# A change to a kernel

A Trainium2 kernel in Tile for eight cores. Each change is traced through the code before it is run; then its result is given, and at the end why.

## The inputs

From the reference program:

~~~python
kernel_name = 'mk_macaron_d1_jaxref_r8_4f45bb'
~~~

The reference program's inputs, by name, type and shape, before any split over the cores:

~~~text
L0_attn_x: bfloat16 [8, 1024, 128]
L0_attn_time_decay: bfloat16 [128]
L0_attn_time_first: bfloat16 [128]
L0_attn_time_mix_k: bfloat16 [1, 1, 128]
L0_attn_time_mix_v: bfloat16 [1, 1, 128]
L0_attn_time_mix_r: bfloat16 [1, 1, 128]
L0_attn_Wk: bfloat16 [128, 128]
L0_attn_Wv: bfloat16 [128, 128]
L0_attn_Wr: bfloat16 [128, 128]
L0_attn_Wo: bfloat16 [128, 128]
L0_ffn_Wq: bfloat16 [128, 512]
L0_ffn_Wkv: bfloat16 [128, 1024]
L0_ffn_Ws: bfloat16 [128, 8]
L0_ffn_Wo: bfloat16 [8, 64, 128]
L0_ffn_bo: bfloat16 [8, 128]
~~~

## The kernel

This version passes the check below.

~~~python
from concourse import bass, mybir
F32 = mybir.dt.float32
BF = mybir.dt.bfloat16
ACT = mybir.ActivationFunctionType
ALU = mybir.AluOpType
LN_S = 5.545177444479562
def input_shard_spec():
    return {"L0_attn_x": (("core_a", "core_b", "hbm"), None, None)}
class K:
    def __init__(self, tc, ins, outs, pools):
        self.tc, self.nc, self.ins, self.outs = tc, tc.nc, ins, outs
        self.const, self.work, self.big, self.psS, self.psA, self.psO = pools
        self.uid = 0
    def aux(self, shape, dtype=F32):
        self.uid += 1
        return self.psA.tile(list(shape), dtype, name="aux%d" % self.uid, tag="aux")
    def tmp(self, shape, dtype, tag, bufs=2):
        self.uid += 1
        return self.work.tile(list(shape), dtype, name="%s_%d" % (tag, self.uid), tag=tag, bufs=bufs)
    def setup(self):
        nc, ins, const = self.nc, self.ins, self.const
        P, G = "L0_attn_", "L0_ffn_"
        nc.scalar.preload_act_table_set("natural_log_exp_and_others")
        self.x0 = const.tile([128, 4, 2, 128], BF, name="x0")
        xv = ins[P + "x"][0].rearrange("(w p b) c -> p w b c", w=4, b=2)
        nc.sync.dma_start(out=self.x0[:, 0:1], in_=xv[:, 0:1])
        self.wkv = const.tile([128, 1024], BF, name="wkv")
        self.wq = const.tile([128, 512], BF, name="wq")
        self.ws = const.tile([128, 8], BF, name="ws")
        nc.scalar.dma_start(out=self.wq[:], in_=ins[G + "Wq"][:, :])
        nc.sync.dma_start(out=self.x0[:, 1:4], in_=xv[:, 1:4])
        nc.scalar.dma_start(out=self.wkv[:], in_=ins[G + "Wkv"][:, :])
        nc.sync.dma_start(out=self.ws[:], in_=ins[G + "Ws"][:, :])
        self.ident = const.tile([128, 128], BF, name="ident")
        nc.gpsimd.memset(self.ident[:], 0.0)
        nc.gpsimd.affine_select(
            out=self.ident[:], in_=self.ident[:], compare_op=ALU.not_equal, fill=1.0, base=0,
            pattern=[[-1, 128]], channel_multiplier=1)
        self.epsb = const.tile([128, 1], F32, name="epsb")
        nc.gpsimd.memset(self.epsb[:], 1e-5)
        self.tie = const.tile([128, 8, 2], F32, name="tie")
        nc.gpsimd.iota(self.tie[:], pattern=[[-1, 8], [0, 2]], base=0, channel_multiplier=0,
                       allow_small_or_imprecise_dtypes=True)
        nc.gpsimd.tensor_scalar(out=self.tie[:], in0=self.tie[:], scalar1=2.0 ** -21, scalar2=0.0, op0=ALU.mult, op1=ALU.add)
        self.ltri = const.tile([128, 128], BF, name="ltri")
        nc.gpsimd.memset(self.ltri[:], 0.0)
        nc.gpsimd.affine_select(
            out=self.ltri[:], in_=self.ltri[:], compare_op=ALU.is_ge, fill=1.0, base=0,
            pattern=[[-1, 128]], channel_multiplier=1)
        self.ones = const.tile([128, 128], BF, name="ones")
        nc.gpsimd.memset(self.ones[:], 1.0)
        self.iota2 = const.tile([128, 128, 2], BF, name="iota2")
        nc.gpsimd.iota(self.iota2[:], pattern=[[1, 128], [0, 2]], base=0, channel_multiplier=0,
                       allow_small_or_imprecise_dtypes=True)
        self.iotap = const.tile([128, 1], F32, name="iotap")
        nc.gpsimd.iota(self.iotap[:], pattern=[[0, 1]], base=0, channel_multiplier=1,
                       allow_small_or_imprecise_dtypes=True)
        self.vaug = [self.big.tile([128, 8, 8, 65], BF, name="vaug%d" % f) for f in range(2)]
        for v in self.vaug:
            nc.gpsimd.memset(v[:, :, :, 64:65], 1.0)
        self.lnsb = const.tile([128, 1], F32, name="lnsb")
        nc.gpsimd.memset(self.lnsb[:], -LN_S)
        self.xnt2 = self.big.tile([128, 1025], BF, name="xnt2")
        nc.gpsimd.memset(self.xnt2[:, 0:1], 0.0)
        self.aa = self.big.tile([128, 1025], F32, name="aa")
        self.bb = self.big.tile([128, 1025], F32, name="bb")
        nc.gpsimd.memset(self.aa[:, 0:1], 0.0)
        nc.gpsimd.memset(self.bb[:, 0:1], 0.0)
    def setup_m(self):
        nc, const = self.nc, self.const
        wT = const.tile([128, 2, 4, 128], BF, name="wT")
        for a, w in enumerate((self.wq, self.wkv)):
            pt = self.aux((128, 4, 128), BF)
            for hp in range(4):
                nc.tensor.transpose(pt[:, hp, :], w[:, hp * 128:hp * 128 + 128], self.ident[:])
            (nc.scalar.copy if a else nc.vector.tensor_copy)(wT[:, a], pt[:])
        self.M = const.tile([128, 2, 4, 128], BF, name="M")
        pm = self.psS.tile([128, 2, 4, 128], F32, name="pm", tag="S")
        for hp in range(4):
            for hb in range(2):
                s = slice(64 * hb, 64 * hb + 64)
                nc.tensor.matmul(pm[:, hb, hp, :], lhsT=wT[s, 0, hp, :], rhs=wT[s, 1, hp, :], start=True, stop=True)
        nc.scalar.copy(self.M[:], pm[:])
    def setup_late(self):
        nc, ins, const = self.nc, self.ins, self.const
        P, G = "L0_attn_", "L0_ffn_"
        self.wof = const.tile([128, 4, 128], BF, name="wof")
        nc.sync.dma_start(out=self.wof[:], in_=ins[G + "Wo"].rearrange("(a b) d e -> (b d) a e", b=2))
        boB = const.tile([16, 128], BF, name="boB")
        nc.sync.dma_start(out=boB[:], in_=ins[G + "bo"][:, :].unsqueeze(1).to_broadcast([8, 2, 128]))
        self.boblk = const.tile([16, 2, 128], BF, name="boblk")
        m2 = const.tile([16, 8, 2], F32, name="m2")
        nc.gpsimd.memset(m2[:], 0.0)
        nc.gpsimd.affine_select(
            out=m2[:], in_=m2[:], compare_op=ALU.not_equal, fill=1.0, base=0,
            pattern=[[-2, 8], [-1, 2]], channel_multiplier=1)
        sel2 = const.tile([16, 2], F32, name="sel2")
        nc.vector.tensor_reduce(out=sel2[:], in_=m2[:].rearrange("p h i -> p i h"), axis=mybir.AxisListType.X, op=ALU.add)
        for i in range(2):
            nc.gpsimd.tensor_scalar(out=self.boblk[:, i, :], in0=boB[:], scalar1=sel2[:, i:i + 1], scalar2=0.0,
                                    op0=ALU.mult, op1=ALU.add)
        def col(name, ap):
            raw = const.tile([128, 1], BF, name=name + "_b")
            nc.sync.dma_start(out=raw[:], in_=ap)
            t = const.tile([128, 1], F32, name=name)
            nc.gpsimd.tensor_copy(t[:], raw[:])
            return t
        td = col("td", ins[P + "time_decay"].rearrange("(p o) -> p o", o=1))
        self.u = col("tf", ins[P + "time_first"].rearrange("(p o) -> p o", o=1))
        mix = {n: col("mix" + n, ins[P + "time_mix_" + n].rearrange("a b (p o) -> p (a b o)", o=1)) for n in "kvr"}
        self.ew = const.tile([128, 1], F32, name="ew")
        nc.scalar.activation(self.ew[:], td[:], ACT.Exp)
        nc.scalar.activation(self.ew[:], self.ew[:], ACT.Exp, scale=-1.0)
        self.eu = const.tile([128, 1], F32, name="eu")
        nc.scalar.activation(self.eu[:], self.u[:], ACT.Exp)
        self.A, self.B = {}, {}
        pt = self.aux((128, 4, 128), BF)
        for k, (n, nm) in enumerate((("k", "Wk"), ("v", "Wv"), ("r", "Wr"), ("o", "Wo"))):
            raw = const.tile([128, 128], BF, name="raw" + n)
            nc.sync.dma_start(out=raw[:], in_=ins[P + nm][:, :])
            nc.tensor.transpose(pt[:, k, :], raw[:], self.ident[:])
        wt = const.tile([128, 4, 128], BF, name="wt")
        nc.vector.tensor_copy(wt[:], pt[:])
        self.wot = wt[:, 3, :]
        for k, n in enumerate("kvr"):
            om = const.tile([128, 1], F32, name="om" + n)
            nc.gpsimd.tensor_scalar(out=om[:], in0=mix[n][:], scalar1=-1.0, scalar2=1.0, op0=ALU.mult, op1=ALU.add)
            for d, s in ((self.A, mix[n]), (self.B, om)):
                d[n] = const.tile([128, 128], BF, name="AB%s%d" % (n, d is self.A))
                nc.gpsimd.tensor_scalar(out=d[n][:], in0=wt[:, k, :], scalar1=s[:], scalar2=0.0, op0=ALU.mult, op1=ALU.add)
    def layernorm(self, X, xn, w0, w1, engines):
        nc = self.nc
        V = nc.vector
        n = 2 * (w1 - w0)
        st = self.tmp([128, n, 6], F32, "st%d" % n)
        for k in range(n):
            V.bn_stats(st[:, k, :], X[:, w0 + k // 2, k % 2, :])
        sm, df, qq, rs, nb = (self.tmp([128, n], F32, t + str(n)) for t in ("sm", "df", "qq", "rs", "nb"))
        V.tensor_tensor(out=df[:], in0=st[:, :, 1], in1=st[:, :, 4], op=ALU.subtract)
        V.tensor_tensor(out=qq[:], in0=st[:, :, 2], in1=st[:, :, 5], op=ALU.add)
        V.tensor_tensor(out=df[:], in0=df[:], in1=df[:], op=ALU.mult)
        V.scalar_tensor_tensor(out=qq[:], in0=df[:], scalar=32.0, in1=qq[:], op0=ALU.mult, op1=ALU.add)
        nc.scalar.activation(rs[:], qq[:], ACT.Ln, bias=self.epsb[:], scale=1.0 / 128)
        nc.scalar.activation(rs[:], rs[:], ACT.Exp, scale=-0.5)
        V.tensor_tensor(out=sm[:], in0=st[:, :, 1], in1=st[:, :, 4], op=ALU.add)
        V.scalar_tensor_tensor(out=nb[:], in0=sm[:], scalar=-0.5, in1=rs[:], op0=ALU.mult, op1=ALU.mult)
        for k in range(n):
            o, i = xn[:, w0 + k // 2, k % 2, :], X[:, w0 + k // 2, k % 2, :]
            e = engines[k % len(engines)]
            if e == "A":
                nc.scalar.activation(o, i, ACT.Identity, bias=nb[:, k:k + 1], scale=rs[:, k:k + 1])
            else:
                (nc.vector if e == "V" else nc.gpsimd).tensor_scalar(
                    out=o, in0=i, scalar1=rs[:, k:k + 1], scalar2=nb[:, k:k + 1], op0=ALU.mult, op1=ALU.add)
    def transposed(self, xn, w):
        pt = self.aux((128, 2, 128), BF)
        for b in range(2):
            self.nc.tensor.transpose(pt[:, b, :], xn[:, w, b, :], self.ident[:])
        return pt
    def ffn_alloc(self, f):
        big = self.big
        s = type("F", (), {})()
        s.f = f
        s.xn = big.tile([128, 4, 2, 128], BF, name="xn%d" % f)
        s.xnT = big.tile([128, 4, 2, 128], BF, name="xnT%d" % f)
        s.v = self.vaug[f]
        s.scr = [self.nc.dram_tensor("scr%d_%d" % (f, w), [32, 128], BF) for w in range(4)]
        s.wpt, s.posB, s.wB, s.sel, s.G, s.selT, s.O = {}, {}, {}, {}, {}, {}, {}
        return s
    def ffn_tokens(self, s, w, vact):
        nc = self.nc
        V = nc.vector
        pt = self.transposed(s.xn, w)
        V.tensor_copy(s.xnT[:, w], pt[:])
        pl = self.aux((128, 2, 8))
        for b in range(2):
            nc.tensor.matmul(pl[:, b, :], lhsT=s.xnT[:, w, b, :], rhs=self.ws[:], start=True, stop=True)
        l = self.tmp([128, 8, 2], F32, "l")
        V.tensor_tensor(out=l[:], in0=pl[:].rearrange("p i h -> p h i"), in1=self.tie[:], op=ALU.add)
        top = self.tmp([128, 2, 8], F32, "top")
        for b in range(2):
            V.max(top[:, b, :], l[:, :, b])
        mask = self.tmp([128, 8, 2], BF, "mask")
        V.tensor_tensor(out=mask[:], in0=l[:], in1=top[:, :, 2].unsqueeze(1).to_broadcast([128, 8, 2]), op=ALU.is_ge)
        sg = self.tmp([128, 8, 2], F32, "sg")
        nc.scalar.activation(sg[:], l[:], ACT.Exp, scale=-1.0)
        pp = self.aux((128, 8, 2))
        nc.tensor.matmul(pp[:], lhsT=self.ltri[:], rhs=mask[:].rearrange("p h i -> p (h i)"), start=True, stop=False)
        nc.tensor.matmul(pp[:, :, 1], lhsT=self.ones[:], rhs=mask[:, :, 0], start=False, stop=True)
        wp = self.tmp([128, 2, 8, 2], BF, "wp")
        off = self.tmp([128, 8, 2], F32, "off")
        nc.gpsimd.tensor_scalar(out=off[:], in0=mask[:], scalar1=-256.0, scalar2=256.0, op0=ALU.mult, op1=ALU.add)
        V.tensor_tensor(out=wp[:, 1], in0=pp[:], in1=off[:], op=ALU.add)
        s.sel[w] = self.tmp([128, 8, 128, 2], BF, "sel", 2)
        V.tensor_tensor(
            out=s.sel[w][:], in0=self.iota2[:].unsqueeze(1).to_broadcast([128, 8, 128, 2]),
            in1=wp[:, 1].unsqueeze(2).to_broadcast([128, 8, 128, 2]), op=ALU.is_equal)
        V.tensor_scalar(out=sg[:], in0=sg[:], scalar1=1.0, scalar2=None, op0=ALU.add)
        V.reciprocal(sg[:], sg[:])
        V.scalar_tensor_tensor(out=wp[:, 0], in0=sg[:], scalar=0.5, in1=mask[:], op0=ALU.mult, op1=ALU.mult)
        pwt = self.aux((32, 128), BF)
        nc.tensor.transpose(pwt[:], wp[:].rearrange("p a h b -> p (a h b)"), self.ident[:])
        wpt = s.wpt[w] = self.tmp([32, 128], BF, "wpt", 5)
        V.tensor_copy(wpt[:], pwt[:])
        scr = s.scr[w]
        nc.sync.dma_start(out=scr[:, :], in_=wpt[:])
        s.posB[w] = self.tmp([128, 8, 256], BF, "posB", 3)
        nc.sync.dma_start(
            out=s.posB[w][:], in_=scr[16:32, :].rearrange("(o h b) t -> o h (b t)", o=1, h=8).to_broadcast([128, 8, 256]))
        s.wB[w] = self.tmp([128, 4, 256], BF, "wB", 3)
        for hb in range(2):
            nc.sync.dma_start(
                out=s.wB[w][64 * hb:64 * hb + 64],
                in_=scr[0:16, :].rearrange("(o a c b) t -> o c a (b t)", o=1, c=2, b=2)[:, hb].to_broadcast([64, 4, 256]))
        for b in range(2):
            pv = self.aux((128, 8, 64))
            nc.tensor.matmul(pv[:].rearrange("p h d -> p (h d)"), lhsT=s.xnT[:, w, b, :], rhs=self.wkv[:, 512:1024], start=True, stop=True)
            (nc.scalar.copy if vact[b] else V.tensor_copy)(s.v[:, 2 * w + b, :, 0:64], pv[:])
    def ffn_query(self, s, w):
        nc = self.nc
        xns = self.tmp([128, 8, 128], BF, "xns")
        Gs = s.G[w] = self.tmp([128, 8, 128], BF, "G")
        for a in range(2):
            px = self.aux((128, 4, 128))
            for b in range(2):
                nc.tensor.matmul(px[:], lhsT=s.xn[:, w, b, :], rhs=s.sel[w][:, 4 * a:4 * a + 4, :, b], start=(b == 0), stop=(b == 1))
            nc.vector.tensor_copy(xns[:, 4 * a:4 * a + 4], px[:])
        for a in range(2):
            pg = self.aux((128, 4, 128))
            for k in range(4):
                h = 4 * a + k
                nc.tensor.matmul(pg[:, k, :], lhsT=self.M[:, h % 2, h // 2, :], rhs=xns[:, h, :], start=True, stop=True)
            nc.scalar.copy(Gs[:, 4 * a:4 * a + 4], pg[:])
        s.selT[w] = self.tmp([128, 8, 256], BF, "selT")
        nc.vector.tensor_scalar(out=s.selT[w][:], in0=s.posB[w][:], scalar1=self.iotap[:], scalar2=None, op0=ALU.is_equal)
    def ffn_scores(self, s, w, j):
        nc = self.nc
        S = self.psS.tile([128, 2, 512], F32, name="S%d_%d_%d" % (s.f, w, j), tag="S")
        for a in range(2):
            nc.tensor.matmul(S[:, a, :], lhsT=s.xnT[:, j // 2, j % 2, :],
                             rhs=s.G[w][:, 4 * a:4 * a + 4].rearrange("p h t -> p (h t)"), start=True, stop=True)
        Pm = self.tmp([128, 8, 128], BF, "Pm", 3)
        nc.scalar.activation(Pm[:].rearrange("p (a h) t -> p a (h t)", a=2), S[:], ACT.Exp, scale=0.125)
        return Pm
    def ffn_values(self, s, w, j, Pm):
        if j == 0:
            s.O[w] = self.psO.tile([128, 2, 512], F32, name="O%d_%d" % (s.f, w), tag="O")
        for h in range(8):
            self.nc.tensor.matmul(s.O[w][:, h // 4, 65 * (h % 4):65 * (h % 4) + 65], lhsT=Pm[:, h, :], rhs=s.v[:, j, h, :],
                                  start=(j == 0 and h % 4 == 0), stop=(j == 7), skip_group_check=True)
    def ffn_finish(self, s, w, X, xout):
        nc = self.nc
        V = nc.vector
        O = s.O[w][:, :, 0:260].rearrange("p a (h d) -> p a h d", d=65)
        rc = self.tmp([128, 2, 4], F32, "rc")
        V.reciprocal(rc[:], O[:, :, :, 64])
        on = self.tmp([128, 2, 4, 64], BF, "on")
        V.tensor_tensor(out=on[:], in0=O[:, :, :, 0:64], in1=rc[:].unsqueeze(3).to_broadcast([128, 2, 4, 64]), op=ALU.mult)
        oT = self.tmp([128, 4, 256], BF, "oT")
        for a in range(2):
            pc = self.aux((128, 2, 256))
            for k in range(2):
                for hb in range(2):
                    h = 4 * a + 2 * k + hb
                    nc.tensor.matmul(pc[64 * hb:64 * hb + 64, k, :], lhsT=on[:, a, 2 * k + hb, :], rhs=s.selT[w][:, h, :], start=True, stop=True)
            V.tensor_tensor(out=oT[:, 2 * a:2 * a + 2], in0=pc[:], in1=s.wB[w][:, 2 * a:2 * a + 2], op=ALU.mult)
        py = self.aux((128, 2, 128))
        nc.tensor.matmul(py[:], lhsT=s.wpt[w][0:16, :], rhs=self.boblk[:], start=True, stop=False, skip_group_check=True)
        for b in range(2):
            for hp in range(4):
                nc.tensor.matmul(py[:, b, :], lhsT=oT[:, hp, 128 * b:128 * b + 128], rhs=self.wof[:, hp, :],
                                 start=False, stop=(hp == 3), skip_group_check=True)
        V.tensor_tensor(out=xout[:, w], in0=py[:], in1=X[:, w], op=ALU.add)
    def ffn_attention(self, s, X, xout, after):
        steps = [(w, j) for w in range(4) for j in range(8)]
        self.ffn_query(s, 0)
        Pm = {steps[0]: self.ffn_scores(s, 0, 0)}
        for k, (w, j) in enumerate(steps):
            if j == 2 and w + 1 < 4:
                self.ffn_query(s, w + 1)
            if k + 1 < len(steps):
                Pm[steps[k + 1]] = self.ffn_scores(s, *steps[k + 1])
            self.ffn_values(s, w, j, Pm.pop((w, j)))
            if j == 7:
                self.ffn_finish(s, w, X, xout)
                after(w)
    def rwkv(self, X, xn, xout, w):
        nc = self.nc
        V = nc.vector
        N = 256
        t0 = 256 * w
        xt = self.xnt2
        pt = self.transposed(xn, w)
        V.tensor_copy(xt[:, 1 + t0:1 + t0 + N].rearrange("c (p b) -> c b p", b=2), pt[:])
        pk, pr = self.aux((128, 2, N)), self.aux((128, N))
        for n, o in (("k", pk[:, 0, :]), ("v", pk[:, 1, :]), ("r", pr[:])):
            nc.tensor.matmul(o, lhsT=self.A[n][:], rhs=xt[:, 1 + t0:1 + t0 + N], start=True, stop=False)
            nc.tensor.matmul(o, lhsT=self.B[n][:], rhs=xt[:, t0:t0 + N], start=False, stop=True)
        E, Gk, er, Ev, Gv, den, num = (self.tmp([128, N], F32, t) for t in ("E", "Gk", "er", "Ev", "Gv", "den", "num"))
        nc.scalar.activation(E[:], pk[:, 0, :], ACT.Exp)
        V.tensor_tensor(out=Ev[:], in0=E[:], in1=pk[:, 1, :], op=ALU.mult)
        nc.scalar.activation(Gk[:], pk[:, 0, :], ACT.Exp, bias=self.u[:])
        nc.scalar.activation(er[:], pr[:], ACT.Exp, scale=-1.0)
        aa, bb = self.aa, self.bb
        for acc, d in ((bb, E), (aa, Ev)):
            V.tensor_tensor_scan(out=acc[:, 1 + t0:1 + t0 + N], data0=self.ew[:].to_broadcast([128, N]), data1=d[:],
                                 initial=acc[:, t0:t0 + 1] if w else 0.0, op0=ALU.mult, op1=ALU.add)
        nc.gpsimd.tensor_scalar(out=Gv[:], in0=Ev[:], scalar1=self.eu[:], scalar2=0.0, op0=ALU.mult, op1=ALU.add)
        nc.gpsimd.tensor_tensor(out=den[:], in0=Gk[:], in1=bb[:, t0:t0 + N], op=ALU.add)
        V.scalar_tensor_tensor(out=den[:], in0=er[:], scalar=1.0, in1=den[:], op0=ALU.add, op1=ALU.mult)
        nc.scalar.activation(den[:], den[:], ACT.Ln, scale=2.0 ** -8)
        nc.scalar.activation(den[:], den[:], ACT.Exp, scale=-1.0, bias=self.lnsb[:])
        nc.gpsimd.tensor_tensor(out=num[:], in0=Gv[:], in1=aa[:, t0:t0 + N], op=ALU.add)
        rw = self.tmp([128, N], BF, "rw")
        V.tensor_tensor(out=rw[:], in0=num[:], in1=den[:], op=ALU.mult)
        po = self.aux((128, 2, 128))
        rwv = rw[:].rearrange("c (p b) -> c b p", b=2)
        for b in range(2):
            nc.tensor.matmul(po[:, b, :], lhsT=rwv[:, b, :], rhs=self.wot, start=True, stop=True)
        V.tensor_tensor(out=xout[:, w], in0=po[:], in1=X[:, w], op=ALU.add)
    def run(self):
        nc, tc, big = self.nc, self.tc, self.big
        self.setup()
        shape = [128, 4, 2, 128]
        x1, x2 = big.tile(shape, F32, name="x1"), big.tile(shape, F32, name="x2")
        x3 = big.tile(shape, BF, name="x3")
        xnr = big.tile(shape, BF, name="xnr")
        f0, f1 = self.ffn_alloc(0), self.ffn_alloc(1)
        self.layernorm(self.x0, f0.xn, 0, 1, "VA")
        self.ffn_tokens(f0, 0, (1, 1))
        self.layernorm(self.x0, f0.xn, 1, 4, "VAPVAP")
        self.setup_m()
        for w in range(1, 4):
            self.ffn_tokens(f0, w, (1, 0))
        self.setup_late()
        def time_mix(w):
            self.layernorm(x1, xnr, w, w + 1, "P")
            self.rwkv(x1, xnr, x2, w)
            self.layernorm(x2, f1.xn, w, w + 1, "P")
            self.ffn_tokens(f1, w, (1, 0))
        self.ffn_attention(f0, self.x0, x1, lambda w: time_mix(w) if w < 3 else None)
        time_mix(3)
        every = big.tile([128, 4, 8, 256], BF, name="every")
        out = self.outs[0]
        with tc.collective(replica_groups=[list(range(8))], shared_outs=[every[:]], sems=4) as cc:
            def send(w):
                cc.remote_dma_broadcast_einops(every[:, w], x3[:, w].rearrange("p b c -> p (b c)"), remote_sem=cc.sems[w],
                                               repeat="R p f -> S p R f")
                cc.wait_inc(cc.sems[w], 16, acquire=[every[:, w]])
                ov = out.rearrange("r (w p b) c -> p w r (b c)", w=4, b=2)
                nc.sync.dma_start(out=ov[:, w], in_=every[:, w])
            self.ffn_attention(f1, x2, x3, send)
def kernel(tc, ins, outs):
    with (
        tc.sbuf_pool(name="const", bufs=1) as const,
        tc.sbuf_pool(name="work", bufs=1) as work,
        tc.sbuf_pool(name="big", bufs=1) as big,
        tc.psum_pool(name="psS", bufs=2) as psS,
        tc.psum_pool(name="psA", bufs=2) as psA,
        tc.psum_pool(name="psO", bufs=1) as psO,
    ):
        K(tc, ins, outs, (const, work, big, psS, psA, psO)).run()
~~~

## The check

Each version is built for the chip and then run in the instruction-level simulator with its race detector on. The run must end, and the outputs must be finite and agree with the reference within bounds. A version can fail by a data race, a semaphore race, a deadlock, NaN or inf, wrong values, a read of memory that it has not written, or a refusal by the build. The simulator fills memory that was never written with NaN and refuses most reads of bytes that still belong to an earlier tile. Tile gives a tile its slot at its first write; tiles of one tag take their slots in the order in which the code first writes them, while other ready work may be reordered; a deadlock over slots is found when the kernel is built. The race detector takes semaphore waits and drains, with what follows from them, as order. Queue order serves between TensorE's matmuls and transposes, except in the row-tile case below; on another engine it does not order a compute instruction's write after an earlier compute instruction's read, whatever the distance. It also counts as data races, when nothing orders them, two engines on one PSUM bank and 32-partition quadrant, reads included; two matmuls from different row tiles of one tiling mode into one bank and quadrant; and two Pool instructions in which different Q7 cores both read or both write the same 16 partitions, the cores being counted from each operand's start partition. A wait on an engine's compute instruction covers its earlier compute instructions. Most reads of SBUF or PSUM bytes last written under another tensor's name are refused, padding included.

## Change 1, to the kernel above

~~~diff
--- before.py
+++ after.py
@@ -11,26 +11,37 @@
         self.tc, self.nc, self.ins, self.outs = tc, tc.nc, ins, outs
         self.const, self.work, self.big, self.psS, self.psA, self.psO = pools
         self.uid = 0
+        self.now = self.act = 0.0
+        self.active = []
     def aux(self, shape, dtype=F32):
         self.uid += 1
         return self.psA.tile(list(shape), dtype, name="aux%d" % self.uid, tag="aux")
     def tmp(self, shape, dtype, tag, bufs=2):
         self.uid += 1
         return self.work.tile(list(shape), dtype, name="%s_%d" % (tag, self.uid), tag=tag, bufs=bufs)
+    def mm(self, out, **kw):
+        n = 1
+        for d in kw["rhs"].shape[1:]:
+            n *= d
+        self.now += max(n / 2100.0, 0.03)
+        self.nc.tensor.matmul(out, **kw)
+    def tp(self, *a):
+        self.now += 0.06
+        self.nc.tensor.transpose(*a)
     def setup(self):
         nc, ins, const = self.nc, self.ins, self.const
         P, G = "L0_attn_", "L0_ffn_"
-        nc.scalar.preload_act_table_set("natural_log_exp_and_others")
         self.x0 = const.tile([128, 4, 2, 128], BF, name="x0")
         xv = ins[P + "x"][0].rearrange("(w p b) c -> p w b c", w=4, b=2)
         nc.sync.dma_start(out=self.x0[:, 0:1], in_=xv[:, 0:1])
+        nc.sync.dma_start(out=self.x0[:, 1:4], in_=xv[:, 1:4])
         self.wkv = const.tile([128, 1024], BF, name="wkv")
         self.wq = const.tile([128, 512], BF, name="wq")
         self.ws = const.tile([128, 8], BF, name="ws")
+        nc.scalar.dma_start(out=self.ws[:], in_=ins[G + "Ws"][:, :])
         nc.scalar.dma_start(out=self.wq[:], in_=ins[G + "Wq"][:, :])
-        nc.sync.dma_start(out=self.x0[:, 1:4], in_=xv[:, 1:4])
-        nc.scalar.dma_start(out=self.wkv[:], in_=ins[G + "Wkv"][:, :])
-        nc.sync.dma_start(out=self.ws[:], in_=ins[G + "Ws"][:, :])
+        nc.scalar.dma_start(out=self.wkv[:, 0:512], in_=ins[G + "Wkv"][:, 0:512])
+        nc.scalar.preload_act_table_set("natural_log_exp_and_others")
         self.ident = const.tile([128, 128], BF, name="ident")
         nc.gpsimd.memset(self.ident[:], 0.0)
         nc.gpsimd.affine_select(
@@ -70,20 +81,23 @@
         nc, const = self.nc, self.const
         wT = const.tile([128, 2, 4, 128], BF, name="wT")
         for a, w in enumerate((self.wq, self.wkv)):
-            pt = self.aux((128, 4, 128), BF)
+            pt = self.psS.tile([128, 4, 128], BF, name="pwT%d" % a, tag="S")
             for hp in range(4):
-                nc.tensor.transpose(pt[:, hp, :], w[:, hp * 128:hp * 128 + 128], self.ident[:])
-            (nc.scalar.copy if a else nc.vector.tensor_copy)(wT[:, a], pt[:])
+                self.tp(pt[:, hp, :], w[:, hp * 128:hp * 128 + 128], self.ident[:])
+            nc.scalar.copy(wT[:, a], pt[:])
+            yield 0.5
         self.M = const.tile([128, 2, 4, 128], BF, name="M")
-        pm = self.psS.tile([128, 2, 4, 128], F32, name="pm", tag="S")
-        for hp in range(4):
-            for hb in range(2):
+        for hb in range(2):
+            pm = self.psS.tile([128, 4, 128], F32, name="pm%d" % hb, tag="S")
+            for hp in range(4):
                 s = slice(64 * hb, 64 * hb + 64)
-                nc.tensor.matmul(pm[:, hb, hp, :], lhsT=wT[s, 0, hp, :], rhs=wT[s, 1, hp, :], start=True, stop=True)
-        nc.scalar.copy(self.M[:], pm[:])
+                self.mm(pm[:, hp, :], lhsT=wT[s, 0, hp, :], rhs=wT[s, 1, hp, :], start=True, stop=True)
+            nc.scalar.copy(self.M[:, hb], pm[:])
+        yield 0.5
     def setup_late(self):
         nc, ins, const = self.nc, self.ins, self.const
         P, G = "L0_attn_", "L0_ffn_"
+        nc.sync.dma_start(out=self.wkv[:, 512:1024], in_=ins[G + "Wkv"][:, 512:1024])
         self.wof = const.tile([128, 4, 128], BF, name="wof")
         nc.sync.dma_start(out=self.wof[:], in_=ins[G + "Wo"].rearrange("(a b) d e -> (b d) a e", b=2))
         boB = const.tile([16, 128], BF, name="boB")
@@ -113,12 +127,14 @@
         nc.scalar.activation(self.ew[:], self.ew[:], ACT.Exp, scale=-1.0)
         self.eu = const.tile([128, 1], F32, name="eu")
         nc.scalar.activation(self.eu[:], self.u[:], ACT.Exp)
+        yield 1.0
         self.A, self.B = {}, {}
         pt = self.aux((128, 4, 128), BF)
         for k, (n, nm) in enumerate((("k", "Wk"), ("v", "Wv"), ("r", "Wr"), ("o", "Wo"))):
             raw = const.tile([128, 128], BF, name="raw" + n)
             nc.sync.dma_start(out=raw[:], in_=ins[P + nm][:, :])
-            nc.tensor.transpose(pt[:, k, :], raw[:], self.ident[:])
+            self.tp(pt[:, k, :], raw[:], self.ident[:])
+        yield 1.0
         wt = const.tile([128, 4, 128], BF, name="wt")
         nc.vector.tensor_copy(wt[:], pt[:])
         self.wot = wt[:, 3, :]
@@ -128,6 +144,7 @@
             for d, s in ((self.A, mix[n]), (self.B, om)):
                 d[n] = const.tile([128, 128], BF, name="AB%s%d" % (n, d is self.A))
                 nc.gpsimd.tensor_scalar(out=d[n][:], in0=wt[:, k, :], scalar1=s[:], scalar2=0.0, op0=ALU.mult, op1=ALU.add)
+            yield 0.5
     def layernorm(self, X, xn, w0, w1, engines):
         nc = self.nc
         V = nc.vector
@@ -138,11 +155,12 @@
         sm, df, qq, rs, nb = (self.tmp([128, n], F32, t + str(n)) for t in ("sm", "df", "qq", "rs", "nb"))
         V.tensor_tensor(out=df[:], in0=st[:, :, 1], in1=st[:, :, 4], op=ALU.subtract)
         V.tensor_tensor(out=qq[:], in0=st[:, :, 2], in1=st[:, :, 5], op=ALU.add)
+        V.tensor_tensor(out=sm[:], in0=st[:, :, 1], in1=st[:, :, 4], op=ALU.add)
         V.tensor_tensor(out=df[:], in0=df[:], in1=df[:], op=ALU.mult)
         V.scalar_tensor_tensor(out=qq[:], in0=df[:], scalar=32.0, in1=qq[:], op0=ALU.mult, op1=ALU.add)
         nc.scalar.activation(rs[:], qq[:], ACT.Ln, bias=self.epsb[:], scale=1.0 / 128)
         nc.scalar.activation(rs[:], rs[:], ACT.Exp, scale=-0.5)
-        V.tensor_tensor(out=sm[:], in0=st[:, :, 1], in1=st[:, :, 4], op=ALU.add)
+        yield 2.4
         V.scalar_tensor_tensor(out=nb[:], in0=sm[:], scalar=-0.5, in1=rs[:], op0=ALU.mult, op1=ALU.mult)
         for k in range(n):
             o, i = xn[:, w0 + k // 2, k % 2, :], X[:, w0 + k // 2, k % 2, :]
@@ -152,10 +170,11 @@
             else:
                 (nc.vector if e == "V" else nc.gpsimd).tensor_scalar(
                     out=o, in0=i, scalar1=rs[:, k:k + 1], scalar2=nb[:, k:k + 1], op0=ALU.mult, op1=ALU.add)
+        yield 1.5 if engines == "P" else 0.9
     def transposed(self, xn, w):
         pt = self.aux((128, 2, 128), BF)
         for b in range(2):
-            self.nc.tensor.transpose(pt[:, b, :], xn[:, w, b, :], self.ident[:])
+            self.tp(pt[:, b, :], xn[:, w, b, :], self.ident[:])
         return pt
     def ffn_alloc(self, f):
         big = self.big
@@ -165,16 +184,25 @@
         s.xnT = big.tile([128, 4, 2, 128], BF, name="xnT%d" % f)
         s.v = self.vaug[f]
         s.scr = [self.nc.dram_tensor("scr%d_%d" % (f, w), [32, 128], BF) for w in range(4)]
-        s.wpt, s.posB, s.wB, s.sel, s.G, s.selT, s.O = {}, {}, {}, {}, {}, {}, {}
+        s.wpt, s.posB, s.wB, s.sel, s.G, s.selT, s.O, s.P = {}, {}, {}, {}, {}, {}, {}, {}
         return s
-    def ffn_tokens(self, s, w, vact):
+    def ffn_keys(self, s, w):
+        pt = self.transposed(s.xn, w)
+        self.nc.vector.tensor_copy(s.xnT[:, w], pt[:])
+        yield 0.7
+    def ffn_v(self, s, w, vact):
+        nc = self.nc
+        for b in range(2):
+            pv = self.aux((128, 8, 64))
+            self.mm(pv[:].rearrange("p h d -> p (h d)"), lhsT=s.xnT[:, w, b, :], rhs=self.wkv[:, 512:1024], start=True, stop=True)
+            (nc.scalar.copy if vact[b] else nc.vector.tensor_copy)(s.v[:, 2 * w + b, :, 0:64], pv[:])
+            yield 0.5
+    def ffn_gate(self, s, w):
         nc = self.nc
         V = nc.vector
-        pt = self.transposed(s.xn, w)
-        V.tensor_copy(s.xnT[:, w], pt[:])
         pl = self.aux((128, 2, 8))
         for b in range(2):
-            nc.tensor.matmul(pl[:, b, :], lhsT=s.xnT[:, w, b, :], rhs=self.ws[:], start=True, stop=True)
+            self.mm(pl[:, b, :], lhsT=s.xnT[:, w, b, :], rhs=self.ws[:], start=True, stop=True)
         l = self.tmp([128, 8, 2], F32, "l")
         V.tensor_tensor(out=l[:], in0=pl[:].rearrange("p i h -> p h i"), in1=self.tie[:], op=ALU.add)
         top = self.tmp([128, 2, 8], F32, "top")
@@ -182,71 +210,77 @@
             V.max(top[:, b, :], l[:, :, b])
         mask = self.tmp([128, 8, 2], BF, "mask")
         V.tensor_tensor(out=mask[:], in0=l[:], in1=top[:, :, 2].unsqueeze(1).to_broadcast([128, 8, 2]), op=ALU.is_ge)
+        off = self.tmp([128, 8, 2], F32, "off")
+        V.tensor_scalar(out=off[:], in0=mask[:], scalar1=-256.0, scalar2=256.0, op0=ALU.mult, op1=ALU.add)
         sg = self.tmp([128, 8, 2], F32, "sg")
         nc.scalar.activation(sg[:], l[:], ACT.Exp, scale=-1.0)
+        yield 1.4
         pp = self.aux((128, 8, 2))
-        nc.tensor.matmul(pp[:], lhsT=self.ltri[:], rhs=mask[:].rearrange("p h i -> p (h i)"), start=True, stop=False)
-        nc.tensor.matmul(pp[:, :, 1], lhsT=self.ones[:], rhs=mask[:, :, 0], start=False, stop=True)
+        self.mm(pp[:], lhsT=self.ltri[:], rhs=mask[:].rearrange("p h i -> p (h i)"), start=True, stop=False)
+        self.mm(pp[:, :, 1], lhsT=self.ones[:], rhs=mask[:, :, 0], start=False, stop=True)
         wp = self.tmp([128, 2, 8, 2], BF, "wp")
-        off = self.tmp([128, 8, 2], F32, "off")
-        nc.gpsimd.tensor_scalar(out=off[:], in0=mask[:], scalar1=-256.0, scalar2=256.0, op0=ALU.mult, op1=ALU.add)
         V.tensor_tensor(out=wp[:, 1], in0=pp[:], in1=off[:], op=ALU.add)
         s.sel[w] = self.tmp([128, 8, 128, 2], BF, "sel", 2)
-        V.tensor_tensor(
-            out=s.sel[w][:], in0=self.iota2[:].unsqueeze(1).to_broadcast([128, 8, 128, 2]),
-            in1=wp[:, 1].unsqueeze(2).to_broadcast([128, 8, 128, 2]), op=ALU.is_equal)
+        for a in range(2):
+            V.tensor_tensor(
+                out=s.sel[w][:, 4 * a:4 * a + 4], in0=self.iota2[:].unsqueeze(1).to_broadcast([128, 4, 128, 2]),
+                in1=wp[:, 1, 4 * a:4 * a + 4].unsqueeze(2).to_broadcast([128, 4, 128, 2]), op=ALU.is_equal)
+        yield 2.0
         V.tensor_scalar(out=sg[:], in0=sg[:], scalar1=1.0, scalar2=None, op0=ALU.add)
         V.reciprocal(sg[:], sg[:])
         V.scalar_tensor_tensor(out=wp[:, 0], in0=sg[:], scalar=0.5, in1=mask[:], op0=ALU.mult, op1=ALU.mult)
+        yield 0.5
         pwt = self.aux((32, 128), BF)
-        nc.tensor.transpose(pwt[:], wp[:].rearrange("p a h b -> p (a h b)"), self.ident[:])
+        self.tp(pwt[:], wp[:].rearrange("p a h b -> p (a h b)"), self.ident[:])
         wpt = s.wpt[w] = self.tmp([32, 128], BF, "wpt", 5)
         V.tensor_copy(wpt[:], pwt[:])
         scr = s.scr[w]
         nc.sync.dma_start(out=scr[:, :], in_=wpt[:])
-        s.posB[w] = self.tmp([128, 8, 256], BF, "posB", 3)
+        s.posB[w] = self.tmp([128, 8, 256], BF, "posB", 4)
         nc.sync.dma_start(
             out=s.posB[w][:], in_=scr[16:32, :].rearrange("(o h b) t -> o h (b t)", o=1, h=8).to_broadcast([128, 8, 256]))
-        s.wB[w] = self.tmp([128, 4, 256], BF, "wB", 3)
+        s.wB[w] = self.tmp([128, 4, 256], BF, "wB", 4)
         for hb in range(2):
             nc.sync.dma_start(
                 out=s.wB[w][64 * hb:64 * hb + 64],
                 in_=scr[0:16, :].rearrange("(o a c b) t -> o c a (b t)", o=1, c=2, b=2)[:, hb].to_broadcast([64, 4, 256]))
-        for b in range(2):
-            pv = self.aux((128, 8, 64))
-            nc.tensor.matmul(pv[:].rearrange("p h d -> p (h d)"), lhsT=s.xnT[:, w, b, :], rhs=self.wkv[:, 512:1024], start=True, stop=True)
-            (nc.scalar.copy if vact[b] else V.tensor_copy)(s.v[:, 2 * w + b, :, 0:64], pv[:])
+        yield 1.0
     def ffn_query(self, s, w):
         nc = self.nc
         xns = self.tmp([128, 8, 128], BF, "xns")
-        Gs = s.G[w] = self.tmp([128, 8, 128], BF, "G")
         for a in range(2):
             px = self.aux((128, 4, 128))
             for b in range(2):
-                nc.tensor.matmul(px[:], lhsT=s.xn[:, w, b, :], rhs=s.sel[w][:, 4 * a:4 * a + 4, :, b], start=(b == 0), stop=(b == 1))
+                self.mm(px[:], lhsT=s.xn[:, w, b, :], rhs=s.sel[w][:, 4 * a:4 * a + 4, :, b], start=(b == 0), stop=(b == 1))
             nc.vector.tensor_copy(xns[:, 4 * a:4 * a + 4], px[:])
+            yield 0.9
+        Gs = self.tmp([128, 8, 128], BF, "G", 3)
         for a in range(2):
             pg = self.aux((128, 4, 128))
             for k in range(4):
                 h = 4 * a + k
-                nc.tensor.matmul(pg[:, k, :], lhsT=self.M[:, h % 2, h // 2, :], rhs=xns[:, h, :], start=True, stop=True)
+                self.mm(pg[:, k, :], lhsT=self.M[:, h % 2, h // 2, :], rhs=xns[:, h, :], start=True, stop=True)
             nc.scalar.copy(Gs[:, 4 * a:4 * a + 4], pg[:])
+            yield 0.9
+        s.G[w] = Gs
+    def ffn_selT(self, s, w):
         s.selT[w] = self.tmp([128, 8, 256], BF, "selT")
-        nc.vector.tensor_scalar(out=s.selT[w][:], in0=s.posB[w][:], scalar1=self.iotap[:], scalar2=None, op0=ALU.is_equal)
+        self.nc.vector.tensor_scalar(out=s.selT[w][:], in0=s.posB[w][:], scalar1=self.iotap[:], scalar2=None, op0=ALU.is_equal)
     def ffn_scores(self, s, w, j):
         nc = self.nc
-        S = self.psS.tile([128, 2, 512], F32, name="S%d_%d_%d" % (s.f, w, j), tag="S")
+        Pm = s.P[w, j] = self.tmp([128, 8, 128], BF, "Pm", 12)
         for a in range(2):
-            nc.tensor.matmul(S[:, a, :], lhsT=s.xnT[:, j // 2, j % 2, :],
-                             rhs=s.G[w][:, 4 * a:4 * a + 4].rearrange("p h t -> p (h t)"), start=True, stop=True)
-        Pm = self.tmp([128, 8, 128], BF, "Pm", 3)
-        nc.scalar.activation(Pm[:].rearrange("p (a h) t -> p a (h t)", a=2), S[:], ACT.Exp, scale=0.125)
-        return Pm
-    def ffn_values(self, s, w, j, Pm):
+            S = self.psS.tile([128, 512], F32, name="S%d_%d_%d_%d" % (s.f, w, j, a), tag="S")
+            self.mm(S[:], lhsT=s.xnT[:, j // 2, j % 2, :], rhs=s.G[w][:, 4 * a:4 * a + 4].rearrange("p h t -> p (h t)"), start=True, stop=True)
+            nc.scalar.activation(Pm[:, 4 * a:4 * a + 4].rearrange("p h t -> p (h t)"), S[:], ACT.Exp, scale=0.125)
+        self.act = max(self.act, self.now) + 0.95
+        self.now = max(self.now, self.act - 1.4)
+    def ffn_values(self, s, w, j):
+        Pm = s.P.pop((w, j))
         if j == 0:
             s.O[w] = self.psO.tile([128, 2, 512], F32, name="O%d_%d" % (s.f, w), tag="O")
         for h in range(8):
-            self.nc.tensor.matmul(s.O[w][:, h // 4, 65 * (h % 4):65 * (h % 4) + 65], lhsT=Pm[:, h, :], rhs=s.v[:, j, h, :],
+            self.mm(s.O[w][:, h // 4, 65 * (h % 4):65 * (h % 4) + 65], lhsT=Pm[:, h, :], rhs=s.v[:, j, h, :],
                                   start=(j == 0 and h % 4 == 0), stop=(j == 7), skip_group_check=True)
     def ffn_finish(self, s, w, X, xout):
         nc = self.nc
@@ -256,68 +290,85 @@
         V.reciprocal(rc[:], O[:, :, :, 64])
         on = self.tmp([128, 2, 4, 64], BF, "on")
         V.tensor_tensor(out=on[:], in0=O[:, :, :, 0:64], in1=rc[:].unsqueeze(3).to_broadcast([128, 2, 4, 64]), op=ALU.mult)
+        yield 1.3
         oT = self.tmp([128, 4, 256], BF, "oT")
         for a in range(2):
             pc = self.aux((128, 2, 256))
             for k in range(2):
                 for hb in range(2):
                     h = 4 * a + 2 * k + hb
-                    nc.tensor.matmul(pc[64 * hb:64 * hb + 64, k, :], lhsT=on[:, a, 2 * k + hb, :], rhs=s.selT[w][:, h, :], start=True, stop=True)
+                    self.mm(pc[64 * hb:64 * hb + 64, k, :], lhsT=on[:, a, 2 * k + hb, :], rhs=s.selT[w][:, h, :], start=True, stop=True)
             V.tensor_tensor(out=oT[:, 2 * a:2 * a + 2], in0=pc[:], in1=s.wB[w][:, 2 * a:2 * a + 2], op=ALU.mult)
+        yield 1.5
         py = self.aux((128, 2, 128))
-        nc.tensor.matmul(py[:], lhsT=s.wpt[w][0:16, :], rhs=self.boblk[:], start=True, stop=False, skip_group_check=True)
+        self.mm(py[:], lhsT=s.wpt[w][0:16, :], rhs=self.boblk[:], start=True, stop=False, skip_group_check=True)
         for b in range(2):
             for hp in range(4):
-                nc.tensor.matmul(py[:, b, :], lhsT=oT[:, hp, 128 * b:128 * b + 128], rhs=self.wof[:, hp, :],
+                self.mm(py[:, b, :], lhsT=oT[:, hp, 128 * b:128 * b + 128], rhs=self.wof[:, hp, :],
                                  start=False, stop=(hp == 3), skip_group_check=True)
         V.tensor_tensor(out=xout[:, w], in0=py[:], in1=X[:, w], op=ALU.add)
-    def ffn_attention(self, s, X, xout, after):
-        steps = [(w, j) for w in range(4) for j in range(8)]
-        self.ffn_query(s, 0)
-        Pm = {steps[0]: self.ffn_scores(s, 0, 0)}
-        for k, (w, j) in enumerate(steps):
-            if j == 2 and w + 1 < 4:
-                self.ffn_query(s, w + 1)
-            if k + 1 < len(steps):
-                Pm[steps[k + 1]] = self.ffn_scores(s, *steps[k + 1])
-            self.ffn_values(s, w, j, Pm.pop((w, j)))
-            if j == 7:
-                self.ffn_finish(s, w, X, xout)
-                after(w)
+        yield 0.8
     def rwkv(self, X, xn, xout, w):
         nc = self.nc
         V = nc.vector
+        P = nc.vector if w == 3 else nc.gpsimd
         N = 256
         t0 = 256 * w
         xt = self.xnt2
         pt = self.transposed(xn, w)
         V.tensor_copy(xt[:, 1 + t0:1 + t0 + N].rearrange("c (p b) -> c b p", b=2), pt[:])
+        yield 0.8
         pk, pr = self.aux((128, 2, N)), self.aux((128, N))
         for n, o in (("k", pk[:, 0, :]), ("v", pk[:, 1, :]), ("r", pr[:])):
-            nc.tensor.matmul(o, lhsT=self.A[n][:], rhs=xt[:, 1 + t0:1 + t0 + N], start=True, stop=False)
-            nc.tensor.matmul(o, lhsT=self.B[n][:], rhs=xt[:, t0:t0 + N], start=False, stop=True)
+            self.mm(o, lhsT=self.A[n][:], rhs=xt[:, 1 + t0:1 + t0 + N], start=True, stop=False)
+            self.mm(o, lhsT=self.B[n][:], rhs=xt[:, t0:t0 + N], start=False, stop=True)
         E, Gk, er, Ev, Gv, den, num = (self.tmp([128, N], F32, t) for t in ("E", "Gk", "er", "Ev", "Gv", "den", "num"))
         nc.scalar.activation(E[:], pk[:, 0, :], ACT.Exp)
+        nc.scalar.activation(er[:], pr[:], ACT.Exp, scale=-1.0)
         V.tensor_tensor(out=Ev[:], in0=E[:], in1=pk[:, 1, :], op=ALU.mult)
-        nc.scalar.activation(Gk[:], pk[:, 0, :], ACT.Exp, bias=self.u[:])
-        nc.scalar.activation(er[:], pr[:], ACT.Exp, scale=-1.0)
+        yield 1.6
         aa, bb = self.aa, self.bb
+        P.tensor_scalar(out=Gk[:], in0=E[:], scalar1=self.eu[:], scalar2=0.0, op0=ALU.mult, op1=ALU.add)
+        P.tensor_scalar(out=Gv[:], in0=Ev[:], scalar1=self.eu[:], scalar2=0.0, op0=ALU.mult, op1=ALU.add)
         for acc, d in ((bb, E), (aa, Ev)):
             V.tensor_tensor_scan(out=acc[:, 1 + t0:1 + t0 + N], data0=self.ew[:].to_broadcast([128, N]), data1=d[:],
                                  initial=acc[:, t0:t0 + 1] if w else 0.0, op0=ALU.mult, op1=ALU.add)
-        nc.gpsimd.tensor_scalar(out=Gv[:], in0=Ev[:], scalar1=self.eu[:], scalar2=0.0, op0=ALU.mult, op1=ALU.add)
-        nc.gpsimd.tensor_tensor(out=den[:], in0=Gk[:], in1=bb[:, t0:t0 + N], op=ALU.add)
+        yield 1.4
+        P.tensor_tensor(out=den[:], in0=Gk[:], in1=bb[:, t0:t0 + N], op=ALU.add)
         V.scalar_tensor_tensor(out=den[:], in0=er[:], scalar=1.0, in1=den[:], op0=ALU.add, op1=ALU.mult)
         nc.scalar.activation(den[:], den[:], ACT.Ln, scale=2.0 ** -8)
         nc.scalar.activation(den[:], den[:], ACT.Exp, scale=-1.0, bias=self.lnsb[:])
-        nc.gpsimd.tensor_tensor(out=num[:], in0=Gv[:], in1=aa[:, t0:t0 + N], op=ALU.add)
+        P.tensor_tensor(out=num[:], in0=Gv[:], in1=aa[:, t0:t0 + N], op=ALU.add)
+        yield 2.6
         rw = self.tmp([128, N], BF, "rw")
         V.tensor_tensor(out=rw[:], in0=num[:], in1=den[:], op=ALU.mult)
+        yield 0.7
         po = self.aux((128, 2, 128))
         rwv = rw[:].rearrange("c (p b) -> c b p", b=2)
         for b in range(2):
-            nc.tensor.matmul(po[:, b, :], lhsT=rwv[:, b, :], rhs=self.wot, start=True, stop=True)
+            self.mm(po[:, b, :], lhsT=rwv[:, b, :], rhs=self.wot, start=True, stop=True)
         V.tensor_tensor(out=xout[:, w], in0=po[:], in1=X[:, w], op=ALU.add)
+        yield 0.8
+    def spawn(self, gen):
+        self.active.append([gen, self.now])
+    def step(self, e):
+        try:
+            lat = next(e[0])
+            e[1] = max(self.now, e[1]) + lat
+        except StopIteration:
+            self.active.remove(e)
+    def pump(self):
+        more = True
+        while more:
+            more = False
+            for e in list(self.active):
+                if e in self.active and e[1] <= self.now:
+                    self.step(e)
+                    more = True
+    def until(self, cond):
+        while not cond():
+            self.now = max(self.now, min(e[1] for e in self.active))
+            self.pump()
     def run(self):
         nc, tc, big = self.nc, self.tc, self.big
         self.setup()
@@ -326,37 +377,125 @@
         x3 = big.tile(shape, BF, name="x3")
         xnr = big.tile(shape, BF, name="xnr")
         f0, f1 = self.ffn_alloc(0), self.ffn_alloc(1)
-        self.layernorm(self.x0, f0.xn, 0, 1, "VA")
-        self.ffn_tokens(f0, 0, (1, 1))
-        self.layernorm(self.x0, f0.xn, 1, 4, "VAPVAP")
-        self.setup_m()
-        for w in range(1, 4):
-            self.ffn_tokens(f0, w, (1, 0))
-        self.setup_late()
-        def time_mix(w):
-            self.layernorm(x1, xnr, w, w + 1, "P")
-            self.rwkv(x1, xnr, x2, w)
-            self.layernorm(x2, f1.xn, w, w + 1, "P")
-            self.ffn_tokens(f1, w, (1, 0))
-        self.ffn_attention(f0, self.x0, x1, lambda w: time_mix(w) if w < 3 else None)
-        time_mix(3)
+        done = set()
+        def seq(*gens):
+            for g in gens:
+                yield from g
+        def mark(gen, *keys):
+            yield from gen
+            done.update(keys)
+        def need(*keys):
+            self.until(lambda: all(k in done for k in keys))
+        first = seq(self.layernorm(self.x0, f0.xn, 0, 1, "VA"), self.ffn_keys(f0, 0), mark(self.ffn_gate(f0, 0), ("g", 0, 0)))
+        sm = self.setup_m()
+        lnr = self.layernorm(self.x0, f0.xn, 1, 4, "P")
+        next(first)
+        next(first)
+        next(sm)
+        next(first)
+        next(sm)
+        next(first)
+        for _ in sm:
+            pass
+        next(lnr)
+        next(first)
+        self.now = 0.0
+        self.active.append([first, 1.0])
+        def front(w):
+            if w:
+                yield from self.ffn_keys(f0, w)
+            yield from mark(self.ffn_v(f0, w, (1, 0)), ("k", 0, w))
+        def front_gates():
+            for w in range(1, 4):
+                yield from mark(self.ffn_gate(f0, w), ("g", 0, w))
+        def fronts():
+            yield from front(0)
+            yield from lnr
+            yield from self.setup_late()
+            for w in range(1, 4):
+                yield from front(w)
+                if w == 1:
+                    self.spawn(front_gates())
+        def query(s, w):
+            while ("g", s.f, w) not in done:
+                yield 0.5
+            yield from mark(self.ffn_query(s, w), ("q", s.f, w))
+        def mix(w):
+            yield from self.ffn_finish(f0, w, self.x0, x1)
+            yield from self.layernorm(x1, xnr, w, w + 1, "VA" if w == 3 else "P")
+            yield from self.rwkv(x1, xnr, x2, w)
+            yield from self.layernorm(x2, f1.xn, w, w + 1, "VA" if w == 3 else "P")
+            yield from self.ffn_keys(f1, w)
+            yield from mark(self.ffn_v(f1, w, (1, 0)), ("k", 1, w))
+            yield from mark(self.ffn_gate(f1, w), ("g", 1, w))
         every = big.tile([128, 4, 8, 256], BF, name="every")
-        out = self.outs[0]
+        ov = self.outs[0].rearrange("r (w p b) c -> p w r (b c)", w=4, b=2)
+        def send(cc, w):
+            yield from self.ffn_finish(f1, w, x2, x3)
+            cc.remote_dma_broadcast_einops(every[:, w], x3[:, w].rearrange("p b c -> p (b c)"), remote_sem=cc.sems[w],
+                                           repeat="R p f -> S p R f")
+            cc.wait_inc(cc.sems[w], 16, acquire=[every[:, w]])
+            nc.sync.dma_start(out=ov[:, w], in_=every[:, w])
+            done.add(("s", w))
+            yield 0
+        self.pending = []
+        def values(lag, end):
+            while self.pending and self.emitted >= self.pending[0][0] + lag and self.pending[0][1:] == self.nxt[0]:
+                _, s, w, j = self.pending.pop(0)
+                self.nxt.pop(0)
+                need(("k", s.f, j // 2))
+                self.ffn_values(s, w, j)
+                if j == 4:
+                    self.ffn_selT(s, w)
+                if j == 7:
+                    self.spawn(end(w))
+                    break
+        self.emitted = 0
+        self.nxt = [(s, w, j) for s in (f0, f1) for w in range(4) for j in range(8)]
+        def scores(s, w, j, lag, end):
+            need(("q", s.f, w))
+            self.ffn_scores(s, w, j)
+            self.pending.append((self.emitted, s, w, j))
+            self.pending.sort(key=lambda p: (p[1].f, p[2], p[3]))
+            self.emitted += 1
+            values(lag, end)
+            self.pump()
+        self.spawn(query(f0, 0))
+        need(("q", 0, 0))
+        self.spawn(fronts())
+        for w in range(4):
+            for j in range(8):
+                need(*((("k", 0, j // 2),) if w == 0 else ()))
+                scores(f0, w, j, 3, mix)
+                if j == 3 and w < 3:
+                    self.spawn(query(f0, w + 1))
+                if j == 4 and w == 3:
+                    self.spawn(query(f1, 0))
         with tc.collective(replica_groups=[list(range(8))], shared_outs=[every[:]], sems=4) as cc:
-            def send(w):
-                cc.remote_dma_broadcast_einops(every[:, w], x3[:, w].rearrange("p b c -> p (b c)"), remote_sem=cc.sems[w],
-                                               repeat="R p f -> S p R f")
-                cc.wait_inc(cc.sems[w], 16, acquire=[every[:, w]])
-                ov = out.rearrange("r (w p b) c -> p w r (b c)", w=4, b=2)
-                nc.sync.dma_start(out=ov[:, w], in_=every[:, w])
-            self.ffn_attention(f1, x2, x3, send)
+            def end(w):
+                return send(cc, w)
+            order = [(w, j) for w in range(2) for j in range(6)] + [(w, j) for w in range(2) for j in (6, 7)]
+            order += [(w, j) for w in (2, 3) for j in range(8)]
+            for k, (w, j) in enumerate(order):
+                while self.pending and self.pending[0][1] is f0:
+                    values(0, mix)
+                    self.pump()
+                if j // 2 == 3:
+                    need(("k", 1, 3))
+                scores(f1, w, j, 3, end)
+                if (w, j) in ((0, 1), (1, 5), (2, 3)):
+                    self.spawn(query(f1, w + 1))
+            while self.pending:
+                values(0, end)
+                self.pump()
+            need(*[("s", w) for w in range(4)])
 def kernel(tc, ins, outs):
     with (
         tc.sbuf_pool(name="const", bufs=1) as const,
         tc.sbuf_pool(name="work", bufs=1) as work,
         tc.sbuf_pool(name="big", bufs=1) as big,
-        tc.psum_pool(name="psS", bufs=2) as psS,
-        tc.psum_pool(name="psA", bufs=2) as psA,
+        tc.psum_pool(name="psS", bufs=3) as psS,
+        tc.psum_pool(name="psA", bufs=3) as psA,
         tc.psum_pool(name="psO", bufs=1) as psO,
     ):
         K(tc, ins, outs, (const, work, big, psS, psA, psO)).run()
~~~

### Trace

1. The diff, in order.
- `K.__init__`, `mm`, `tp`: Python time counters around matmul and transpose.
- `setup`: DMAs reordered; `ws` moves to the scalar queue; `wkv` is loaded only for `[:, 0:512]`; the table preload moves.
- `setup_m`: a generator; `pwT0`, `pwT1`, `pm0`, `pm1` use tag "S", one bank each.
- `setup_late`: a generator whose first line is a DMA into `wkv[:, 512:1024]`; `pt` lives across a yield.
- `layernorm`: a generator; `sm` is computed earlier.
- `ffn_tokens` is split into `ffn_keys`, `ffn_v`, `ffn_gate`; `off` moves to Vector; `sel` is written in halves; `posB` and `wB` get 4 slots.
- `ffn_query`, `ffn_selT`, `ffn_scores`, `ffn_values`: G gets 3 slots, Pm gets 12, S becomes one bank.
- `ffn_finish`, `rwkv`: generators; `Gk` is now E times `eu`; engine `P` depends on w.
- `spawn`, `step`, `pump`, `until`: a trace-time scheduler.
- `run`: new emission order. Pools: psS 3, psA 3, psO 1.

2. PSUM space. S tiles are `[128, 512]` F32, which is 2048 bytes, one bank; three slots make 3 banks. The largest aux tile, `(128, 2, 256)` F32, is 2048 bytes; three slots make 3 banks. O is `[128, 2, 512]` F32, 2 banks. The sum is 8 of 8 banks, so it fits.

3. Row tiles in `setup_m`. The operands start at partitions 0 and 64 (`s = slice(64 * hb, 64 * hb + 64)`). Could two row tiles meet in one bank? The tile `pm` is made inside `for hb`, so hb=0 writes `pm0` and hb=1 writes `pm1`. The Trainium skill's PSUM page warns that different row tiles must not access one bank at once; here two live tiles hold different banks. `pm1` may take the slot of `pwT0`, after `nc.scalar.copy(wT[:, 0], pt[:])`. Closed by the per-hb tile.

4. Aux tiles across yields. Do three held aux tiles block the tag? `pk` and `pr` are read by the E, er and Ev lines before `yield 1.6`. `pl`, `pp`, `px`, `pg`, `pc`, `py` and `po` are each read before the next yield. Only `pt` in `setup_late` spans one (`yield 1.0`, then `tensor_copy(wt[:], pt[:])`). One held slot leaves two. Closed.

5. `sel` with 2 slots. `sel[0]` and `sel[1]` take both; `sel[2]` needs the reads of query(f0,0), which `need(("q", 0, 0))` has emitted before `fronts` is spawned. `sel[3]` needs query(f0,1), spawned at w=0, j=3; that query needs only `xn`, `M`, xns and G, none waiting on `sel[3]`. For f1, `sel` of w=3 needs query(f1,1), spawned at (0,1), with G index 5 needing index 2 freed. No cycle appears.

6. Pm with 12 slots in the last phase. The order emits (0,0..5), (1,0..5), (0,6), (0,7), (1,6), (1,7). `values` proceeds only when `self.pending[0][1:] == self.nxt[0]`, so six tiles of w=1 are held until (0,6) and (0,7) are consumed. Together with the lag that is about ten held. Under 12.

7. `aa`, `bb` and `xnt2` between windows. rwkv(w) reads column t0, written by rwkv(w-1). Could mix(w) overtake mix(w-1)? Each step sets `e[1] = max(self.now, e[1]) + lat`, above the current time, so one pump advances each generator once or so, and the earlier one starts eight score steps ahead. Emission stays in window order.

8. Writers of `wkv`. Before, one line filled all 1024 columns in `setup`. Now `setup` has
`nc.scalar.dma_start(out=self.wkv[:, 0:512], in_=ins[G + "Wkv"][:, 0:512])`
and the other half is only in `setup_late`:
`nc.sync.dma_start(out=self.wkv[:, 512:1024], in_=ins[G + "Wkv"][:, 512:1024])`.
The readers: `setup_m` uses columns up to 512 (`hp * 128 + 128`, last 512), which are covered. `ffn_v` reads `rhs=self.wkv[:, 512:1024]`. Which of the two comes first in emission?

9. Running the emission. `setup_late` is now a generator, so its DMA exists only once it is advanced. In the preamble only `first`, `sm` and `lnr` are advanced: `first` covers layernorm, `ffn_keys(f0, 0)` and `ffn_gate(f0, 0)`; none calls `setup_late` or `ffn_v`. Then query(f0,0) is spawned and `need(("q", 0, 0))` runs. Then `self.spawn(fronts())`. Its body is, in sequence:
`yield from front(0)`
`yield from lnr`
`yield from self.setup_late()`.
front(0) skips keys because w is 0 and goes to `mark(self.ffn_v(f0, w, (1, 0)), ("k", 0, w))`. The first advance of `fronts` therefore emits the b=0 matmul `rhs=self.wkv[:, 512:1024]`, then the copy into `s.v[:, 0, :, 0:64]`. The second advance emits b=1. Only after both does lnr finish, and only then does the DMA line of `setup_late` run.

10. Could Tile order the DMA ahead of that matmul? Dependencies follow traced accesses: the matmul is traced first, the DMA after it. The pair is a write after a read, so the DMA is made to wait for the matmul. No other line writes columns 512 to 1023 of `wkv` earlier; the memsets touch `ident`, `epsb`, `ltri`, `ones`, `vaug`, `lnsb`, `xnt2`, `aa` and `bb`. The tile is in `const` with one slot and its own name. So both matmuls for w=0 read 512 bf16 columns on all 128 partitions that nothing has written, on every schedule.

11. Does that read reach execution? `need(("k", 0, 0))` at w=0, j=0 forces front(0) to finish, so the two matmuls are in the program. Values with j=0 and j=1 would then use `s.v` from NaN bytes if the run went on. Windows 1 to 3 come after the DMA and are covered.

12. Remaining operands. `off` on Vector reads `mask` and writes F32 in SBUF: legal. `Gk` and `Gv` on Pool or Vector read SBUF only, with `eu` as a pointer scalar. `eu` comes from `setup_late`, emitted in `fronts` before front(1), so before any mix. Legal and written.

13. Weighing. The slot, bank and order questions close in steps 2 to 7. The half of `wkv` read by `ffn_v(f0, 0)` before its only load is emitted is certain, and it is met in the first values projection. The forecast is a failure on a read of memory never written; NaN in the outputs is the same fault seen later.

Verdict before the run: it reads memory that it has not written, or goes out of bounds (chance of passing: 3 in 100).

### Result

The version read memory that it had not written, or went out of bounds.

~~~text
concourse.bass_interp.WorkerFailure: Worker process crashed during simulation: 1 (exit code 1), 2 (exit code 1), 3 (exit code 1), 4 (exit code 1), 5 (exit code 1), 6 (exit code 1), 7 (exit code 1), 8 (exit code 1)
Worker 1 raised RuntimeError: Attempt to read data for sbuf tensor wkv_115 (id: 7) accessed memory that's uninitialized
(The other workers' errors are in this exception's `raised`, and on stderr.)
~~~

## Trying a fix

Steps 8 to 11 found this fault: `wkv_115` in the message is the tile `wkv`, whose columns 512 to 1023 `ffn_v(f0, 0)` reads before `setup_late` is advanced. The repair must trace that load first. Scores of `f1` likewise read `xnT` for j 4 and 5 with no `need` for ("k", 1, 2), so that is closed too.

~~~diff
--- before.py
+++ after.py
@@ -37,4 +37,5 @@
         nc.sync.dma_start(out=self.x0[:, 1:4], in_=xv[:, 1:4])
         self.wkv = const.tile([128, 1024], BF, name="wkv")
+        nc.sync.dma_start(out=self.wkv[:, 512:1024], in_=ins[G + "Wkv"][:, 512:1024])
         self.wq = const.tile([128, 512], BF, name="wq")
         self.ws = const.tile([128, 8], BF, name="ws")
@@ -98,5 +99,4 @@
         nc, ins, const = self.nc, self.ins, self.const
         P, G = "L0_attn_", "L0_ffn_"
-        nc.sync.dma_start(out=self.wkv[:, 512:1024], in_=ins[G + "Wkv"][:, 512:1024])
         self.wof = const.tile([128, 4, 128], BF, name="wof")
         nc.sync.dma_start(out=self.wof[:], in_=ins[G + "Wo"].rearrange("(a b) d e -> (b d) a e", b=2))
@@ -481,6 +481,5 @@
                     values(0, mix)
                     self.pump()
-                if j // 2 == 3:
-                    need(("k", 1, 3))
+                need(("k", 1, j // 2))
                 scores(f1, w, j, 3, end)
                 if (w, j) in ((0, 1), (1, 5), (2, 3)):
~~~

The load of columns 512 to 1023 is now traced in `setup`, ahead of every reader, and adds no tile. The added `need` can only advance generators already spawned: the first scores of `f1` drain the pending values of `f0`, so `mix(3)` is active before j reaches 6. PSUM stays at 8 banks. The remaining risk is a race in the new emission order that the first fault hid, such as a Pool pair inside `rwkv`. Chance of passing: 80 in 100.

The patched version passed the check.

The run confirms the load's new place: the patch cures the fault. It was not run on a chip. The change's late load of columns 512 to 1023 is given up, though the split and the rest of the new emission order stay. The cause's "for j 4 and 5" is incomplete: j of 2 and 3 lacked a `need` for ("k", 1, 1) too, and the new line covers both. No run tested that line alone, and the message does not concern it.

## Why change 1 failed

The deciding rule is that a read of bytes which nothing has written cannot be mended by a write traced later: Tile derives order from the access history, so that write is only made to wait for the read. The check then refuses the read as one of memory never written, as the message says. Before the change, one DMA in `setup` filled all 1024 columns ahead of every reader. A chip would be harmed too (not run): the window-0 value projections would multiply by whatever the SBUF bytes held.

The trace in hindsight. The forecast before the change's run was right. Steps 8 to 10 decided it.

Step 5 says that query(f0,1) needs only `xn`, `M`, xns and G. It also reads `s.sel[1]`, which holds its own slot and is written before `sel[2]`, so the conclusion stands.

Step 6 gives only a rough count, "about ten held". By the time (0,6) is scored, (0,0) to (0,5) are consumed. The peak is nine, first reached when (1,6) is scored: the six tiles of w=1, (0,6), (0,7) and the new tile. So 12 slots suffice.

Step 7 rests on an estimate of generator pace, and its "eight score steps ahead" does not hold for the last pair. With a lag of 3, `mix(2)` is spawned once (3,1) is scored, and `mix(3)` in the drain after (3,7), six steps later.

The trace did not ask whether the f1 scores wait for their keys. `ffn_scores` reads `s.xnT[:, j // 2]`, but the loop waited on keys only for j of 6 and 7. For j of 2 to 5 the order rested on the pace of the generators, so step 13 was too quick to call the order questions closed. The patched version makes that order explicit. Its pass bears out the slot and window-order closings for its own emission order only.

To carry over. When a load is split and one part moves into a function turned generator, find the point where that generator is first advanced to the load and check that every reader of that part is traced after it.
